# A change to a kernel

A Trainium2 kernel in raw Bass. Each change is traced through the code before it is run; then its result is given, and at the end why.

## The inputs

The reference program's inputs, by name, type and shape:

~~~text
x: float32 [8, 2048, 64]
adj: int32 [2048, 2048]
L0_gnn_W_w: float32 [64, 64]
L0_gnn_W_b: float32 [64]
L0_gnn_a: float32 [128, 2048]
L1_gnn_Wh: float32 [4, 64, 64]
L1_gnn_bh: float32 [4, 64]
L1_gnn_Wo: float32 [64, 256]
L1_gnn_bo: float32 [64]
L1_gnn_gamma: float32 [64]
L1_gnn_beta: float32 [64]
~~~

## The kernel

This version passes the check below. Parts that the changes do not touch are left out, as marked.

~~~python
from contextlib import ExitStack, contextmanager
import concourse.bass as bass
from concourse import mybir
ALU = mybir.AluOpType
ACT = mybir.ActivationFunctionType
AX = mybir.AxisListType
F32 = mybir.dt.float32
F16 = mybir.dt.float16
BF16 = mybir.dt.bfloat16
I32 = mybir.dt.int32
U32 = mybir.dt.uint32
P = 128
B, N, D = 8, 2048, 64
H = 4
NT = N // P
BD = B * D
BANK = 512
MASKED_SCORE = 1e16
EPS = 1e-5
LAYER1 = B * H
INSTANCES = LAYER1 + B
OPERAND_DMAS = 7
def build(nc, x, adj, w0, b0, a, wh, bh, wo, bo, gamma, beta, out):
    ctx = ExitStack()
    with ctx:
        def sb(name, shape, dt):
            return ctx.enter_context(nc.sbuf_tensor(name, shape, dt))
        def dram(name, shape, dt):
            return nc.dram_tensor(name, shape, dt, kind="Internal").ap()
        made = {}
        def sem(name):
            if name not in made:
                made[name] = ctx.enter_context(nc.semaphore(name))
            return made[name]
        h_hi_d = dram("h_hi_d", [INSTANCES * D, N], F16)
        h_lo_d = dram("h_lo_d", [INSTANCES * D, N], F16)
        h_d = dram("h_d", [INSTANCES, P, NT * D], F32)
        cat_d = dram("cat_d", [P, B * NT, H * D], F32)
        out2_d = dram("out2_d", [B, P, NT * D], F32)
        mask = sb("mask", [P, NT * N], BF16)
        xs = sb("xs", [P, B * NT * D], F32)
        x_btc = xs[:, :].rearrange("p (b t c) -> p b t c", b=B, t=NT)
        ident = sb("ident", [P, P], F32)
        ident16 = sb("ident16", [P, P], BF16)
        node_on = sb("node_on", [P, NT], F32)
        w_nat = sb("w_nat", [P, 7 * D], F32)
        w0T2 = sb("w0T2", [P, P], F32)
        whT2 = sb("whT2", [P, H * D], F32)
# ... lines 49 to 56 left out
        q_head = operands[:, 0]
        q_tail = operands[:, 1]
        k_both = operands[:, 2]
        v_rows = sb("v_rows", [P, 2, NT * D], F32)
        scores = sb("scores", [P, 2, N], F32)
        probs = sb("probs", [P, 2, N], F32)
        probsT = sb("probsT", [P, 4, BANK], F32)
        mask_slot = sb("mask_slot", [P, 2, N], BF16)
        outs = sb("outs", [P, 2, NT * D], F32)
        neg_max0 = sb("neg_max0", [P, 2], F32)
        neg_max = sb("neg_max", [P, 2], F32)
        row_sum = sb("row_sum", [P, 2, NT], F32)
        row_inv = sb("row_inv", [P, 2], F32)
        adj_slot = scores[:, :, :].bitcast(I32)
        h_hi = probs[:, :, :].rearrange("p u n -> p (u n)").bitcast(F16)
        h_lo = operands[:, 0:2].rearrange("p a u n -> p (a u n)")
        shifted = k_both[:, 0, 0:2 * BD]
        a_in = v_rows[:, :, :].rearrange("p u n -> p (u n)")
        work = probsT[:, :, :]
        work2 = outs[:, :, :].rearrange("p u n -> p (u n)").rearrange("p (k n) -> p k n", k=4)
        h32 = mask_slot[:, :, :].rearrange("p u n -> p (u n)").bitcast(F32)
        small = sb("small", [P, 4, NT], F32)
        ps = ctx.enter_context(nc.psum_tensor("ps", [P, 8, BANK], F32))
        block = ctx.enter_context(nc.Block())
        def pair(ap):
            return ap.rearrange("p (b c) -> p b c", c=D)
        def attention(first, last, eng, step):
            def head(instance, parity, fresh):
                for t in range(4):
                    def tile(lag, t=t):
                        if t >= lag:
                            return parity, t - lag
                        return None if fresh else (1 - parity, NT + t - lag)
                    step(instance * NT + t, t % 2, instance, t, parity, tile)
            def body(instance, parity):
                with strided(eng, 4, NT, 2) as t:
                    for u in range(2):
                        step(instance * NT + t + u, u, instance, t + u, parity, lambda lag: (parity, t + u - lag))
            head(first, 0, True)
            with strided(eng, first, last - 2, 2) as i:
                for k in range(2):
                    body(i + k, k)
                    head(i + k + 1, 1 - k, False)
            body(last - 2, 0)
            head(last - 1, 1, False)
            body(last - 1, 1)
            for t in range(NT, NT + 3):
                step((last - 1) * NT + t, t % 2, last - 1, None, 1, lambda lag: (1, t - lag) if t - lag < NT else None)
        @contextmanager
        def strided(eng, first, end, by):
            with eng.Fori(first // by, end // by) as i:
                yield i * by
        def col(ap, i, w=1):
            return ap[:, i * w:(i + 1) * w] if isinstance(i, int) else ap[:, bass.ts(i, w)]
        def gate(eng, name):
            eng.sem_inc(sem(f"{name}_gate"), 1)
        def since(eng, s, n):
            if not (isinstance(n, int) and n <= 0):
                eng.wait_ge(s, n)
        def p1_h(u):
            return probs[:, u, 0:2 * H * D].rearrange("p (s n) -> p s n", s=2)
        def p1_hi(u):
            return probs[:, u, 1024:1024 + 256].bitcast(F16).rearrange("p (q n) -> p q n", q=2)
        def p1_lo(u):
            return probs[:, u, 1536:1536 + 256].bitcast(F16).rearrange("p (q n) -> p q n", q=2)
        def p1_x(u):
            return scores[:, u, 0:P]
        def p1_xT(u):
            return scores[:, u, P:2 * P]
        def p2_in(u):
            return scores[:, u, 0:2 * H * D]
        def p2_zT(u):
            return scores[:, u, 512:1024].rearrange("p (k s n) -> p k s n", k=2, s=2)
        def p2_h(u):
            return probs[:, u, 0:2 * D]
        def p2_hi(u):
            return probs[:, u, 128:192].bitcast(F16)
        def p2_lo(u):
            return probs[:, u, 256:320].bitcast(F16)
        f_y, f_c, f_q, f_o = probs[:, 0, 0:1024], probs[:, 0, 1024:2048], probs[:, 1, 0:1024], probs[:, 1, 1024:2048]
        ones16 = k_both[:, 1, 0:P]
        @block.sync
        def _(sp):
# ... lines 140 to 153 left out
            def load_adj(t, u):
                sp.dma_start(adj_slot[:, u, :],
                             adj.rearrange("(p t) m -> p (t m)", t=NT)[:, bass.ts(t, N)]).then_inc(sem(f"adj_loaded{u}"), 16)
# ... lines 157 to 168 left out
            with sp.Fori(0, B) as b:
                with strided(sp, 0, NT // 2, 2) as tp:
                    for u in range(2):
                        k = b * (NT // 2) + tp + u
                        sp.wait_ge(sem("p1_h_copied"), k + 1)
                        for h in range(H):
                            sp.dma_start(h_d[b * H + h][:, bass.ts(tp + u, 2 * D)].rearrange("p (s d) -> p s d", s=2),
                                         p1_h(u)[:, :, h * D:(h + 1) * D]).then_inc(sem(f"p1_stored{u}"), 16)
                        sp.wait_ge(sem("p1_lo"), k + 1)
                        for part, d in ((p1_hi, h_hi_d), (p1_lo, h_lo_d)):
                            for q in range(2):
                                sp.dma_start(d[bass.ds(b * (H * D) + q * P, P), bass.ts(tp + u, 2 * P)],
                                             part(u)[:, q, :]).then_inc(sem(f"p1_stored{u}"), 16)
            for u in range(2):
                sp.wait_ge(sem(f"p1_stored{u}"), 16 * 8 * (B * NT // 4))
            def load(instance, parity):
                s = sem(f"operands{parity}")
                rows_ = bass.ds(instance * D, D) if not isinstance(instance, int) else slice(instance * D, instance * D + D)
                for half in range(2):
                    w = slice(half * D, half * D + D)
                    sp.dma_start(q_head[w, parity, :], h_hi_d[rows_, :]).then_inc(s, 16)
                    sp.dma_start(q_tail[w, parity, :], h_lo_d[rows_, :]).then_inc(s, 16)
                    sp.dma_start(k_both[w, parity, :], (h_lo_d if half else h_hi_d)[rows_, :]).then_inc(s, 16)
                sp.dma_start(v_rows[:, parity, :], h_d[instance]).then_inc(s, 16)
            load(0, 0)
            load(1, 1)
            def finished(i, parity):
                sp.wait_ge(sem("normed"), (i + 1) * NT)
            def serve1(b, h, more):
                i = b * H + h
                finished(i, h % 2)
                sp.dma_start(cat_d[:, bass.ts(b, NT), h * D:(h + 1) * D],
                             outs[:, h % 2, :].rearrange("p (t d) -> p t d", t=NT)).then_inc(sem(f"out_stored{h % 2}"), 16)
                if more:
                    load(i + 2, h % 2)
            with sp.Fori(0, B - 1) as b:
                for h in range(H):
                    serve1(b, h, True)
            for h in range(H):
                serve1(B - 1, h, h < 2)
            for u in range(2):
                sp.wait_ge(sem(f"out_stored{u}"), 16 * (LAYER1 // 2))
            def load_cat(k, u):
                sp.dma_start(p2_in(u), cat_d[:, bass.ts(k, 2), :].rearrange("p t d -> p (t d)")).then_inc(sem(f"p2_in{u}"), 16)
            load_cat(0, 0)
            load_cat(1, 1)
            with strided(sp, 2, B * NT // 2, 2) as k:
                for u in range(2):
                    sp.wait_ge(sem("p2_zT"), k + u - 1)
                    load_cat(k + u, u)
            for u in range(2):
                sp.wait_ge(sem(f"p2_stored{u}"), 16 * 5 * (B * NT // 4))
            load(LAYER1, 0)
            load(LAYER1 + 1, 1)
            def serve2(b, u, more):
                finished(b + LAYER1, u)
                sp.dma_start(out2_d[b], outs[:, u, :]).then_inc(sem(f"out_stored{u}"), 16)
                if more:
                    load(b + LAYER1 + 2, u)
            with strided(sp, 0, B - 2, 2) as b:
                for u in range(2):
                    serve2(b + u, u, True)
            for u in range(2):
                serve2(B - 2 + u, u, False)
            for u in range(2):
                sp.wait_ge(sem(f"out_stored{u}"), 16 * (INSTANCES // 2))
            with sp.Fori(0, B) as b:
                sp.dma_start(f_y, out2_d[b]).then_inc(sem("f_in"), 16)
# ... lines 237 to 240 left out
        def _(pool):
            pool.memset(ident[:, :], 0.0).then_inc(sem("pool_const"), 1)
            pool.memset(node_on[:, :], 1.0).then_inc(sem("pool_const"), 1)
            pool.memset(half_neg[:, :], -0.5).then_inc(sem("pool_const"), 1)
            pool.memset(w0T2[:, :], 0.0).then_inc(sem("w0T2_cleared"), 1)
            pool.memset(shifted[0:1, :], 0.0).then_inc(sem("shift_cleared"), 1)
            pool.wait_ge(sem("pool_const"), 3)
            pool.affine_select(out=ident[:, :], in_=ident[:, :], compare_op=ALU.not_equal, fill=1.0,
                               base=0, pattern=[[-1, P]], channel_multiplier=1).then_inc(sem("pool_const"), 1)
            pool.memset(node_on[0:1, 0:1], 0.0).then_inc(sem("pool_const"), 1)
            pool.wait_ge(sem("pool_const"), 5)
            pool.tensor_copy(ident16[:, :], ident[:, :]).then_inc(sem("pool_const"), 1)
            pool.wait_ge(sem("x_loaded"), 16 * B)
            with strided(pool, 0, NT, 2) as t:
                for u in range(2):
                    pool.wait_ge(sem("xT"), t + u)
                    gate(pool, "pool")
                    pool.tensor_copy(pair(work[:, u, :]), x_btc[:, :, t + u, :]).then_inc(sem("x_staged"), 1)
            with pool.Fori(0, NT) as i:
                pool.wait_ge(sem("a_var"), i + 1)
                pool.tensor_tensor(small[:, 3, 0:B], small[:, 2, 0:B], half_neg[:, 0:B], ALU.pow).then_inc(sem("a_rstd"), 1)
            pool.wait_ge(sem("x1_done"), NT)
            with strided(pool, 0, B * NT // 2, 2) as k:
                for u in range(2):
                    pool.wait_ge(sem("p1_xT"), k + u)
                    gate(pool, "pool")
                    pool.tensor_copy(p1_x(u), col(xs, k + u, P)).then_inc(sem("p1_x"), 1)
            def step(g, u, instance, t, parity, tile):
                if t is None:
                    return
                since(pool, sem("masked1"), g - 1)
                gate(pool, "pool")
                pool.tensor_copy(mask_slot[:, u, :].bitcast(U32), col(mask, t, N).bitcast(U32)).then_inc(sem("mask_staged"), 1)
            pool.wait_ge(sem("mask_ready"), NT)
            attention(0, LAYER1, pool, step)
            with pool.Fori(0, B) as b:
                with strided(pool, 0, NT // 2, 2) as tp:
                    for u in range(2):
                        k = b * (NT // 2) + tp + u
                        pool.wait_ge(sem("p2_h_copied"), k + 1)
                        pool.dma_start(h_d[b + LAYER1][:, bass.ts(tp + u, 2 * D)], p2_h(u)).then_inc(sem(f"p2_stored{u}"), 16)
                        pool.wait_ge(sem("p2_lo"), k + 1)
                        for part, d in ((p2_hi, h_hi_d), (p2_lo, h_lo_d)):
                            for s in range(2):
                                pool.dma_start(d[bass.ds((b + LAYER1) * D, D), bass.ds((tp + u) * (2 * P) + s * P, P)],
                                               part(u)[s * D:(s + 1) * D, :]).then_inc(sem(f"p2_stored{u}"), 16)
            attention(LAYER1, INSTANCES, pool, step)
            with pool.Fori(0, 2 * B) as i:
                pool.wait_ge(sem("f_var"), i + 1)
                pool.tensor_tensor(small[:, 3, :], small[:, 2, :], half_neg[:, :], ALU.pow).then_inc(sem("f_rstd"), 1)
        @block.tensor
        def _(pe):
            pe.wait_ge(sem("pool_const"), 6)
            pe.wait_ge(sem("weights_loaded"), 16 * 10)
            pe.transpose(ps[0:D, 0, 0:D], w_nat[0:D, 0:D], ident[0:D, 0:D])
            for k in range(2):
# ... lines 297 to 327 left out
            with strided(pe, 0, NT // 4, 2) as sweep:
                for u in range(2):
                    pe.wait_ge(sem("neigh_free"), 4 * (sweep + u) + 4)
                    pe.wait_ge(sem("mask_made"), 1)
                    def products(t, hi, lo, start, stop):
                        for j in range(4):
                            m = mask[:, bass.ds(t * N + (sweep + u) * (4 * P) + j * P, P)]
                            pe.matmul(ps[:, 4 * u + j, :], m, hi, start=start, stop=False)
                            last = pe.matmul(ps[:, 4 * u + j, :], m, lo, start=False, stop=stop)
                        return last
# ... lines 338 to 342 left out
                    products(NT - 1, h_hi[:, (NT - 2) * BD:(NT - 1) * BD], h_lo[:, (NT - 2) * BD:(NT - 1) * BD],
                             False, True).then_inc(sem("neigh_ready"), 1)
            pe.wait_ge(sem("x1_done"), NT)
            with strided(pe, 0, B * NT // 2, 2) as k:
                for u in range(2):
                    pe.wait_ge(sem("p1_x"), k + u + 1)
                    pe.wait_ge(sem("p1_xT_copied"), k + u)
                    pe.transpose(ps[:, u, 0:P], p1_x(u), ident[:, :]).then_inc(sem("p1_xT"), 1)
                    pe.wait_ge(sem("p1_xT_copied"), k + u + 1)
                    pe.wait_ge(sem("p1_h_copied"), k + u)
                    for s in range(2):
                        last = pe.matmul(ps[:, 2 + 2 * u + s, 0:H * D], p1_xT(u)[s * D:(s + 1) * D, :],
                                         whT2[s * D:(s + 1) * D, :], start=True, stop=True)
                    last.then_inc(sem("p1_h"), 1)
                    pe.wait_ge(sem("p1_h_copied"), k + u + 1)
                    pe.wait_ge(sem("p1_lo"), k + u)
                    for q in range(2):
                        for s in range(2):
                            last = pe.transpose(ps[:, 6 + u, (2 * q + s) * P:(2 * q + s + 1) * P],
                                                p1_h(u)[:, s, q * P:(q + 1) * P], ident[:, :])
                    last.then_inc(sem("p1_hT"), 1)
            def step(g, u, instance, t, parity, tile):
                def half(c):
                    since(pe, sem(f"masked{c}"), g)
                    for q in range(2):
                        o = ps[:, 2 * c + q, :]
                        w = slice((2 * c + q) * BANK, (2 * c + q + 1) * BANK)
                        k = col(k_both[:, parity], t, P)
                        pe.matmul(o, k, q_head[:, parity, w], start=True, stop=False)
                        last = pe.matmul(o, k, q_tail[:, parity, w], start=False, stop=True)
                    last.then_inc(sem(f"scores{c}"), 1)
                lagged = tile(2)
                def turn(q):
                    bank = 4 + q % 3
                    since(pe, sem(f"turned_copied{(3, 1, 2, 0)[q]}"), g - 1 if q == 3 else g - 2)
                    for j in range(4):
                        c = 4 * q + j
                        last = pe.transpose(ps[:, bank, j * P:(j + 1) * P], probs[:, u, c * P:(c + 1) * P], ident[:, :])
                    last.then_inc(sem(f"turned{q}"), 1)
                def weigh(q, old):
                    pe.wait_ge(sem(f"turned_copied{q}"), g - 1)
                    for j in range(4):
                        c = 4 * q + j
                        last = pe.matmul(ps[:, 7, 0:D], probsT[:, q, j * P:(j + 1) * P],
                                         v_rows[:, old, c * D:(c + 1) * D], start=(c == 0), stop=(c == NT - 1))
                    return last
                if t is not None:
                    if isinstance(t, int) and t == 0:
                        pe.wait_ge(sem(f"operands{parity}"), (instance - parity) * (8 * OPERAND_DMAS) + 16 * OPERAND_DMAS)
                    half(0)
                if lagged:
                    pe.wait_ge(sem("exp_done"), g - 1)
                    turn(0)
                    turn(1)
                    turn(2)
                if t is not None:
                    half(1)
                if lagged:
                    since(pe, sem("normed"), g - 2)
                    weigh(0, lagged[0])
                    turn(3)
                    weigh(1, lagged[0])
                    weigh(2, lagged[0])
                    weigh(3, lagged[0]).then_inc(sem("weighed"), 1)
            attention(0, LAYER1, pe, step)
            with strided(pe, 0, B * NT // 2, 2) as k:
                for u in range(2):
# ... lines 410 to 414 left out
                                                p2_in(u)[:, s * H * D + kk * P:s * H * D + (kk + 1) * P], ident[:, :])
                    last.then_inc(sem("p2_zT"), 1)
                    pe.wait_ge(sem("p2_zT_copied"), k + u + 1)
                    pe.wait_ge(sem("p2_h_copied"), k + u)
                    for s in range(2):
                        for kk in range(2):
                            last = pe.matmul(ps[:, 2 + u, s * D:(s + 1) * D], p2_zT(u)[:, kk, s, :], woT[:, kk, :],
                                             start=(kk == 0), stop=(kk == 1))
                    last.then_inc(sem("p2_h"), 1)
                    pe.wait_ge(sem("p2_h_copied"), k + u + 1)
                    pe.wait_ge(sem("p2_lo"), k + u)
                    pe.transpose(ps[:, 4 + u, 0:P], p2_h(u), ident[:, :]).then_inc(sem("p2_hT"), 1)
            attention(LAYER1, INSTANCES, pe, step)
        @block.scalar
        def _(act):
            act.wait_ge(sem("a_turned"), 4)
            for q in range(4):
                act.copy(aT[:, 4 * q:4 * q + 4, :], ps[:, 2 + q, :].rearrange("p (j n) -> p j n", j=4)).then_inc(sem("a_copied"), 1)
            with strided(act, 0, NT, 2) as t:
                for u in range(2):
                    act.wait_ge(sem("xT"), t + u + 1)
                    act.wait_ge(sem("h_ready"), t + u)
                    act.copy(work2[:, u, :], ps[:, 4 + u, :]).then_inc(sem("xT_copied"), 1)
                    act.wait_ge(sem("h32"), t + u + 1)
                    act.activation(h_hi[:, bass.ts(t + u, BD)], h32[:, u * BD:(u + 1) * BD], ACT.Copy,
                                   scale=node_on[:, bass.ds(t + u, 1)]).then_inc(sem("hi_made"), 1)
            act.wait_ge(sem("hsum_ready"), 1)
            act.copy(hsum[:, :], ps[:, 4, :]).then_inc(sem("hsum_copied"), 1)
            with act.Fori(0, NT) as i:
                act.wait_ge(sem("a_centred"), i + 1)
                act.square(work[:, 3, :], work[:, 2, :]).then_inc(sem("a_squared"), 1)
            with strided(act, 0, B * NT // 2, 2) as k:
                for u in range(2):
                    act.wait_ge(sem("p1_xT"), k + u + 1)
                    act.copy(p1_xT(u), ps[:, u, 0:P]).then_inc(sem("p1_xT_copied"), 1)
                    act.wait_ge(sem("p1_h"), k + u + 1)
                    act.wait_ge(sem(f"p1_stored{u}"), k * 64)
                    act.copy(p1_h(u), ps[:, 2 + 2 * u:4 + 2 * u, 0:H * D]).then_inc(sem("p1_h_copied"), 1)
                    act.wait_ge(sem("p1_hT"), k + u + 1)
                    act.copy(p1_hi(u), ps[:, 6 + u, :].rearrange("p (q n) -> p q n", q=2)).then_inc(sem("p1_hi"), 1)
            def step(g, u, instance, t, parity, tile):
                if tile(1):
                    old, tt = tile(1)
                    act.wait_ge(sem("masked1"), g)
                    since(act, sem("turned3"), g - 2)
                    act.activation(probs[:, 1 - u, :], scores[:, 1 - u, :], ACT.Exp, bias=neg_max[:, 1 - u:2 - u], scale=-1.0,
                                   accum_out=col(row_sum[:, old], tt)).then_inc(sem("exp_done"), 1)
                if tile(2):
                    for q in (0, 2):
                        act.wait_ge(sem(f"turned{q}"), g - 1)
                        since(act, sem("weighed"), g - 2)
                        act.copy(probsT[:, q, :], ps[:, 4 + q % 3, :]).then_inc(sem(f"turned_copied{q}"), 1)
            attention(0, LAYER1, act, step)
            with strided(act, 0, B * NT // 2, 2) as k:
                for u in range(2):
                    act.wait_ge(sem("p2_zT"), k + u + 1)
                    for kk in range(2):
                        last = act.activation(p2_zT(u)[:, kk], ps[:, u, kk * 2 * P:(kk + 1) * 2 * P].rearrange("p (s n) -> p s n", s=2),
                                              ACT.Identity, bias=bh_col[:, kk:kk + 1])
                    last.then_inc(sem("p2_biased"), 1)
                    act.wait_ge(sem("p2_h"), k + u + 1)
                    act.wait_ge(sem(f"p2_stored{u}"), k * 40)
                    act.copy(p2_h(u), ps[:, 2 + u, 0:2 * D]).then_inc(sem("p2_h_copied"), 1)
                    act.wait_ge(sem("p2_hT"), k + u + 1)
                    act.copy(p2_hi(u), ps[:, 4 + u, 0:P]).then_inc(sem("p2_hi"), 1)
            attention(LAYER1, INSTANCES, act, step)
            with act.Fori(0, B) as b:
                for k in range(2):
                    act.wait_ge(sem("f_centred"), 2 * b + k + 1)
                    act.square(f_q, f_c).then_inc(sem("f_squared"), 1)
        @block.vector
        def _(dve):
# ... lines 487 to 548 left out
            with dve.Fori(0, NT) as t:
# ... lines 550 to 552 left out
                m = mask[:, bass.ts(t, N)]
                dve.tensor_scalar(m, m, -1.0, MASKED_SCORE, ALU.add, ALU.mult).then_inc(sem("mask_ready"), 1)
            with strided(dve, 0, B * NT // 2, 2) as k:
                for u in range(2):
                    dve.wait_ge(sem("p1_hi"), k + u + 1)
                    dve.tensor_tensor(p1_lo(u), ps[:, 6 + u, :].rearrange("p (q n) -> p q n", q=2), p1_hi(u), ALU.subtract).then_inc(sem("p1_lo"), 1)
            def step(g, u, instance, t, parity, tile):
                def masked(c):
                    dve.wait_ge(sem(f"scores{c}"), g + 1)
                    if c == 1:
                        dve.wait_ge(sem("masked0"), g + 1)
                    w = slice(c * 2 * BANK, (c + 1) * 2 * BANK)
                    if c == 0:
                        dve.wait_ge(sem("mask_staged"), g + 1)
                        since(dve, sem("exp_done"), g - 1)
                    gate(dve, "dve")
                    start = 3.0e38 if c == 0 else neg_max0[:, u:u + 1]
                    dve.tensor_tensor_reduce(scores[:, u, w], ps[:, 2 * c:2 * c + 2, :].rearrange("p a n -> p (a n)"), mask_slot[:, u, w],
                                             -1.0, start, ALU.add, ALU.min,
                                             (neg_max0 if c == 0 else neg_max)[:, u:u + 1]).then_inc(sem(f"masked{c}"), 1)
                def copy(q):
                    dve.wait_ge(sem(f"turned{q}"), g - 1)
                    since(dve, sem("weighed"), g - 2)
                    dve.tensor_copy(probsT[:, q, :], ps[:, 4 + q % 3, :]).then_inc(sem(f"turned_copied{q}"), 1)
                if t is not None:
                    masked(0)
                if tile(3):
                    old, tt = tile(3)
                    dve.wait_ge(sem("inverse"), g - 2)
                    dve.wait_ge(sem("weighed"), g - 2)
                    if isinstance(tt, int) and tt == 0:
                        since(dve, sem(f"out_stored{parity}"), (instance - parity) * 8)
                    dve.tensor_scalar(col(outs[:, old], tt, D), ps[:, 7, 0:D], row_inv[:, 1 - u:2 - u], None, ALU.mult).then_inc(sem("normed"), 1)
                if tile(2):
                    copy(1)
                if t is not None:
                    masked(1)
                if tile(2):
                    old, tt = tile(2)
                    dve.reciprocal(row_inv[:, u:u + 1], col(row_sum[:, old], tt)).then_inc(sem("inverse"), 1)
                    copy(3)
            attention(0, LAYER1, dve, step)
            with strided(dve, 0, B * NT // 2, 2) as k:
                for u in range(2):
                    dve.wait_ge(sem("p2_biased"), k + u + 1)
                    z = scores[:, u, 512:1024]
                    dve.scalar_tensor_tensor(z, z, 0.2, z, ALU.mult, ALU.max).then_inc(sem("p2_zT_copied"), 1)
                    dve.wait_ge(sem("p2_hi"), k + u + 1)
                    dve.tensor_tensor(p2_lo(u), ps[:, 4 + u, 0:P], p2_hi(u), ALU.subtract).then_inc(sem("p2_lo"), 1)
            attention(LAYER1, INSTANCES, dve, step)
            def grid(ap):
                return ap.rearrange("p (t c) -> p t c", c=D)
            def spread(ap):
                return ap.rearrange("p (t o) -> p t o", o=1).to_broadcast([P, NT, D])
            def row(k):
                return rows[:, k:k + 1, :].to_broadcast([P, NT, D])
# ... lines 609 to 636 left out
_INS = ['x', 'adj', 'L0_gnn_W_w', 'L0_gnn_W_b', 'L0_gnn_a', 'L1_gnn_Wh', 'L1_gnn_bh', 'L1_gnn_Wo', 'L1_gnn_bo',
        'L1_gnn_gamma', 'L1_gnn_beta']
def kernel(**inputs):
# ... lines 640 to 645 left out
    for name in _INS:
        v = _np.ascontiguousarray(inputs[name])
        arrays[f"in_{name}"] = v
        args.append(nc.dram_tensor(f"in_{name}", v.shape, _mybir.dt.from_np(v.dtype), kind="ExternalInput").ap())
    args.append(nc.dram_tensor("out_0", (B, N, D), F32, kind="ExternalOutput").ap())
# ... lines 651 to 654 left out
~~~

## The check

Each version is built for the chip and then run in the instruction-level simulator with its race detector on. The run must end, and the outputs must be finite and agree with the reference within bounds. A version can fail by a data race, a semaphore race, a deadlock, NaN or inf, wrong values, a read of memory that it has not written, or a refusal by the build. The simulator fills memory that was never written with NaN and refuses most reads of bytes that still belong to an earlier tile.

## Change 1, to the kernel above

~~~diff
--- before.py
+++ after.py
@@ -15,11 +15,12 @@
 NT = N // P
 BD = B * D
 BANK = 512
+SCALE = 32768.0
 MASKED_SCORE = 1e16
 EPS = 1e-5
 LAYER1 = B * H
 INSTANCES = LAYER1 + B
-OPERAND_DMAS = 7
+OPERAND_DMAS = 8
 def build(nc, x, adj, w0, b0, a, wh, bh, wo, bo, gamma, beta, out):
     ctx = ExitStack()
     with ctx:
@@ -32,9 +33,14 @@
             if name not in made:
                 made[name] = ctx.enter_context(nc.semaphore(name))
             return made[name]
-        h_hi_d = dram("h_hi_d", [INSTANCES * D, N], F16)
-        h_lo_d = dram("h_lo_d", [INSTANCES * D, N], F16)
-        h_d = dram("h_d", [INSTANCES, P, NT * D], F32)
+        hT_hi_d = dram("hT_hi_d", [LAYER1 * D, N], F16)
+        hT_lo_d = dram("hT_lo_d", [LAYER1 * D, N], F16)
+        h_hi_d = dram("h_hi_d", [P, B * NT, H * D], F16)
+        h_lo_d = dram("h_lo_d", [P, B * NT, H * D], F16)
+        h2T_hi_d = dram("h2T_hi_d", [B * D, N], F16)
+        h2T_lo_d = dram("h2T_lo_d", [B * D, N], F16)
+        h2_hi_d = dram("h2_hi_d", [P, B * NT * D], F16)
+        h2_lo_d = dram("h2_lo_d", [P, B * NT * D], F16)
         cat_d = dram("cat_d", [P, B * NT, H * D], F32)
         out2_d = dram("out2_d", [B, P, NT * D], F32)
         mask = sb("mask", [P, NT * N], BF16)
@@ -42,6 +48,7 @@
         x_btc = xs[:, :].rearrange("p (b t c) -> p b t c", b=B, t=NT)
         ident = sb("ident", [P, P], F32)
         ident16 = sb("ident16", [P, P], BF16)
+        ident_h = sb("ident_h", [P, P], F16)
         node_on = sb("node_on", [P, NT], F32)
         w_nat = sb("w_nat", [P, 7 * D], F32)
         w0T2 = sb("w0T2", [P, P], F32)
@@ -57,10 +64,12 @@
         q_head = operands[:, 0]
         q_tail = operands[:, 1]
         k_both = operands[:, 2]
-        v_rows = sb("v_rows", [P, 2, NT * D], F32)
+        v_parts = sb("v_parts", [P, 2, 2, NT * D], F16)
+        v_hi, v_lo = v_parts[:, 0], v_parts[:, 1]
         scores = sb("scores", [P, 2, N], F32)
         probs = sb("probs", [P, 2, N], F32)
-        probsT = sb("probsT", [P, 4, BANK], F32)
+        probsT = sb("probsT", [P, 2, 4, BANK], F16)
+        probsT_hi, probsT_lo = probsT[:, 0], probsT[:, 1]
         mask_slot = sb("mask_slot", [P, 2, N], BF16)
         outs = sb("outs", [P, 2, NT * D], F32)
         neg_max0 = sb("neg_max0", [P, 2], F32)
@@ -71,8 +80,8 @@
         h_hi = probs[:, :, :].rearrange("p u n -> p (u n)").bitcast(F16)
         h_lo = operands[:, 0:2].rearrange("p a u n -> p (a u n)")
         shifted = k_both[:, 0, 0:2 * BD]
-        a_in = v_rows[:, :, :].rearrange("p u n -> p (u n)")
-        work = probsT[:, :, :]
+        a_in = v_parts[:, :, :, :].rearrange("p a u n -> p (a u n)").bitcast(F32)
+        work = probsT[:, :, :, :].rearrange("p a k n -> p (a k n)").bitcast(F32).rearrange("p (k n) -> p k n", k=4)
         work2 = outs[:, :, :].rearrange("p u n -> p (u n)").rearrange("p (k n) -> p k n", k=4)
         h32 = mask_slot[:, :, :].rearrange("p u n -> p (u n)").bitcast(F32)
         small = sb("small", [P, 4, NT], F32)
@@ -113,12 +122,16 @@
         def since(eng, s, n):
             if not (isinstance(n, int) and n <= 0):
                 eng.wait_ge(s, n)
-        def p1_h(u):
-            return probs[:, u, 0:2 * H * D].rearrange("p (s n) -> p s n", s=2)
+        def part16(u, at, n):
+            return probs[:, u, at // 2:(at + n) // 2].bitcast(F16)
         def p1_hi(u):
-            return probs[:, u, 1024:1024 + 256].bitcast(F16).rearrange("p (q n) -> p q n", q=2)
+            return part16(u, 0, 512)
         def p1_lo(u):
-            return probs[:, u, 1536:1536 + 256].bitcast(F16).rearrange("p (q n) -> p q n", q=2)
+            return part16(u, 512, 512)
+        def p1_hiT(u):
+            return part16(u, 1024, 512)
+        def p1_loT(u):
+            return part16(u, 1536, 512)
         def p1_x(u):
             return scores[:, u, 0:P]
         def p1_xT(u):
@@ -127,12 +140,16 @@
             return scores[:, u, 0:2 * H * D]
         def p2_zT(u):
             return scores[:, u, 512:1024].rearrange("p (k s n) -> p k s n", k=2, s=2)
-        def p2_h(u):
-            return probs[:, u, 0:2 * D]
         def p2_hi(u):
-            return probs[:, u, 128:192].bitcast(F16)
+            return part16(u, 0, P)
         def p2_lo(u):
-            return probs[:, u, 256:320].bitcast(F16)
+            return part16(u, P, P)
+        def p2_hiT(u):
+            return part16(u, 2 * P, P)
+        def p2_loT(u):
+            return part16(u, 3 * P, P)
+        def ps16(bank, at, n):
+            return ps[:, bank, at // 2:(at + n) // 2].bitcast(F16)
         f_y, f_c, f_q, f_o = probs[:, 0, 0:1024], probs[:, 0, 1024:2048], probs[:, 1, 0:1024], probs[:, 1, 1024:2048]
         ones16 = k_both[:, 1, 0:P]
         @block.sync
@@ -170,28 +187,37 @@
                 with strided(sp, 0, NT // 2, 2) as tp:
                     for u in range(2):
                         k = b * (NT // 2) + tp + u
-                        sp.wait_ge(sem("p1_h_copied"), k + 1)
-                        for h in range(H):
-                            sp.dma_start(h_d[b * H + h][:, bass.ts(tp + u, 2 * D)].rearrange("p (s d) -> p s d", s=2),
-                                         p1_h(u)[:, :, h * D:(h + 1) * D]).then_inc(sem(f"p1_stored{u}"), 16)
                         sp.wait_ge(sem("p1_lo"), k + 1)
                         for part, d in ((p1_hi, h_hi_d), (p1_lo, h_lo_d)):
-                            for q in range(2):
-                                sp.dma_start(d[bass.ds(b * (H * D) + q * P, P), bass.ts(tp + u, 2 * P)],
-                                             part(u)[:, q, :]).then_inc(sem(f"p1_stored{u}"), 16)
+                            sp.dma_start(d[:, bass.ts(k, 2), :],
+                                         part(u).rearrange("p (s n) -> p s n", s=2)).then_inc(sem(f"p1_stored{u}"), 16)
+                        sp.wait_ge(sem("p1_hiT"), k + 1)
+                        sp.wait_ge(sem("p1_loT"), k + 1)
+                        for part, d in ((p1_hiT, hT_hi_d), (p1_loT, hT_lo_d)):
+                            sp.dma_start(d[bass.ts(b, H * D), bass.ts(tp + u, 2 * P)].rearrange("(q p) n -> p q n", q=2),
+                                         part(u).rearrange("p (q n) -> p q n", q=2)).then_inc(sem(f"p1_stored{u}"), 16)
             for u in range(2):
-                sp.wait_ge(sem(f"p1_stored{u}"), 16 * 8 * (B * NT // 4))
-            def load(instance, parity):
+                sp.wait_ge(sem(f"p1_stored{u}"), 16 * 4 * (B * NT // 4))
+            def load(instance, parity, hT_hi, hT_lo, h_hi_rows, h_lo_rows):
                 s = sem(f"operands{parity}")
-                rows_ = bass.ds(instance * D, D) if not isinstance(instance, int) else slice(instance * D, instance * D + D)
+                rows_ = slice(instance * D, instance * D + D) if isinstance(instance, int) else bass.ts(instance, D)
                 for half in range(2):
                     w = slice(half * D, half * D + D)
-                    sp.dma_start(q_head[w, parity, :], h_hi_d[rows_, :]).then_inc(s, 16)
-                    sp.dma_start(q_tail[w, parity, :], h_lo_d[rows_, :]).then_inc(s, 16)
-                    sp.dma_start(k_both[w, parity, :], (h_lo_d if half else h_hi_d)[rows_, :]).then_inc(s, 16)
-                sp.dma_start(v_rows[:, parity, :], h_d[instance]).then_inc(s, 16)
-            load(0, 0)
-            load(1, 1)
+                    sp.dma_start(q_head[w, parity, :], hT_hi[rows_, :]).then_inc(s, 16)
+                    sp.dma_start(q_tail[w, parity, :], hT_lo[rows_, :]).then_inc(s, 16)
+                    sp.dma_start(k_both[w, parity, :], (hT_lo if half else hT_hi)[rows_, :]).then_inc(s, 16)
+                for v, d in ((v_hi, h_hi_rows), (v_lo, h_lo_rows)):
+                    sp.dma_start(v[:, parity, :].rearrange("p (t d) -> p t d", t=NT), d).then_inc(s, 16)
+            def load1(b, h):
+                load(b * H + h, h % 2, hT_hi_d, hT_lo_d,
+                     h_hi_d[:, tiles(b), h * D:(h + 1) * D], h_lo_d[:, tiles(b), h * D:(h + 1) * D])
+            def load2(b, parity):
+                load(b, parity, h2T_hi_d, h2T_lo_d,
+                     *(col(d, b, NT * D).rearrange("p (t d) -> p t d", t=NT) for d in (h2_hi_d, h2_lo_d)))
+            def tiles(b):
+                return slice(b * NT, (b + 1) * NT) if isinstance(b, int) else bass.ts(b, NT)
+            load1(0, 0)
+            load1(0, 1)
             def finished(i, parity):
                 sp.wait_ge(sem("normed"), (i + 1) * NT)
             def serve1(b, h, more):
@@ -200,7 +226,7 @@
                 sp.dma_start(cat_d[:, bass.ts(b, NT), h * D:(h + 1) * D],
                              outs[:, h % 2, :].rearrange("p (t d) -> p t d", t=NT)).then_inc(sem(f"out_stored{h % 2}"), 16)
                 if more:
-                    load(i + 2, h % 2)
+                    load1(b + h // 2, (h + 2) % H)
             with sp.Fori(0, B - 1) as b:
                 for h in range(H):
                     serve1(b, h, True)
@@ -217,14 +243,14 @@
                     sp.wait_ge(sem("p2_zT"), k + u - 1)
                     load_cat(k + u, u)
             for u in range(2):
-                sp.wait_ge(sem(f"p2_stored{u}"), 16 * 5 * (B * NT // 4))
-            load(LAYER1, 0)
-            load(LAYER1 + 1, 1)
+                sp.wait_ge(sem(f"p2_stored{u}"), 16 * 6 * (B * NT // 4))
+            load2(0, 0)
+            load2(1, 1)
             def serve2(b, u, more):
                 finished(b + LAYER1, u)
                 sp.dma_start(out2_d[b], outs[:, u, :]).then_inc(sem(f"out_stored{u}"), 16)
                 if more:
-                    load(b + LAYER1 + 2, u)
+                    load2(b + 2, u)
             with strided(sp, 0, B - 2, 2) as b:
                 for u in range(2):
                     serve2(b + u, u, True)
@@ -250,6 +276,7 @@
             pool.memset(node_on[0:1, 0:1], 0.0).then_inc(sem("pool_const"), 1)
             pool.wait_ge(sem("pool_const"), 5)
             pool.tensor_copy(ident16[:, :], ident[:, :]).then_inc(sem("pool_const"), 1)
+            pool.tensor_copy(ident_h[:, :], ident[:, :]).then_inc(sem("pool_const"), 1)
             pool.wait_ge(sem("x_loaded"), 16 * B)
             with strided(pool, 0, NT, 2) as t:
                 for u in range(2):
@@ -269,20 +296,21 @@
                 if t is None:
                     return
                 since(pool, sem("masked1"), g - 1)
-                gate(pool, "pool")
-                pool.tensor_copy(mask_slot[:, u, :].bitcast(U32), col(mask, t, N).bitcast(U32)).then_inc(sem("mask_staged"), 1)
+                pool.dma_start(mask_slot[:, u, :], col(mask, t, N)).then_inc(sem(f"mask_staged{u}"), 16)
             pool.wait_ge(sem("mask_ready"), NT)
             attention(0, LAYER1, pool, step)
             with pool.Fori(0, B) as b:
                 with strided(pool, 0, NT // 2, 2) as tp:
                     for u in range(2):
                         k = b * (NT // 2) + tp + u
-                        pool.wait_ge(sem("p2_h_copied"), k + 1)
-                        pool.dma_start(h_d[b + LAYER1][:, bass.ts(tp + u, 2 * D)], p2_h(u)).then_inc(sem(f"p2_stored{u}"), 16)
                         pool.wait_ge(sem("p2_lo"), k + 1)
-                        for part, d in ((p2_hi, h_hi_d), (p2_lo, h_lo_d)):
+                        for part, d in ((p2_hi, h2_hi_d), (p2_lo, h2_lo_d)):
+                            pool.dma_start(d[:, bass.ts(k, 2 * D)], part(u)).then_inc(sem(f"p2_stored{u}"), 16)
+                        pool.wait_ge(sem("p2_hiT"), k + 1)
+                        pool.wait_ge(sem("p2_loT"), k + 1)
+                        for part, d in ((p2_hiT, h2T_hi_d), (p2_loT, h2T_lo_d)):
                             for s in range(2):
-                                pool.dma_start(d[bass.ds((b + LAYER1) * D, D), bass.ds((tp + u) * (2 * P) + s * P, P)],
+                                pool.dma_start(d[bass.ts(b, D), bass.ds((tp + u) * (2 * P) + s * P, P)],
                                                part(u)[s * D:(s + 1) * D, :]).then_inc(sem(f"p2_stored{u}"), 16)
             attention(LAYER1, INSTANCES, pool, step)
             with pool.Fori(0, 2 * B) as i:
@@ -290,7 +318,7 @@
                 pool.tensor_tensor(small[:, 3, :], small[:, 2, :], half_neg[:, :], ALU.pow).then_inc(sem("f_rstd"), 1)
         @block.tensor
         def _(pe):
-            pe.wait_ge(sem("pool_const"), 6)
+            pe.wait_ge(sem("pool_const"), 7)
             pe.wait_ge(sem("weights_loaded"), 16 * 10)
             pe.transpose(ps[0:D, 0, 0:D], w_nat[0:D, 0:D], ident[0:D, 0:D])
             for k in range(2):
@@ -349,17 +377,16 @@
                     pe.wait_ge(sem("p1_xT_copied"), k + u)
                     pe.transpose(ps[:, u, 0:P], p1_x(u), ident[:, :]).then_inc(sem("p1_xT"), 1)
                     pe.wait_ge(sem("p1_xT_copied"), k + u + 1)
-                    pe.wait_ge(sem("p1_h_copied"), k + u)
                     for s in range(2):
                         last = pe.matmul(ps[:, 2 + 2 * u + s, 0:H * D], p1_xT(u)[s * D:(s + 1) * D, :],
                                          whT2[s * D:(s + 1) * D, :], start=True, stop=True)
                     last.then_inc(sem("p1_h"), 1)
-                    pe.wait_ge(sem("p1_h_copied"), k + u + 1)
-                    pe.wait_ge(sem("p1_lo"), k + u)
-                    for q in range(2):
-                        for s in range(2):
-                            last = pe.transpose(ps[:, 6 + u, (2 * q + s) * P:(2 * q + s + 1) * P],
-                                                p1_h(u)[:, s, q * P:(q + 1) * P], ident[:, :])
+                    pe.wait_ge(sem("p1_lo"), k + u + 1)
+                    for part, half in ((p1_hi, 0), (p1_lo, 1)):
+                        for q in range(2):
+                            for s in range(2):
+                                last = pe.transpose(ps16(6 + u, half * 512 + (2 * q + s) * P, P),
+                                                    part(u)[:, s * H * D + q * P:s * H * D + (q + 1) * P], ident_h[:, :])
                     last.then_inc(sem("p1_hT"), 1)
             def step(g, u, instance, t, parity, tile):
                 def half(c):
@@ -374,17 +401,19 @@
                 lagged = tile(2)
                 def turn(q):
                     bank = 4 + q % 3
-                    since(pe, sem(f"turned_copied{(3, 1, 2, 0)[q]}"), g - 1 if q == 3 else g - 2)
+                    since(pe, sem(f"part_lo{(3, 1, 2, 0)[q]}"), g - 1 if q == 3 else g - 2)
                     for j in range(4):
                         c = 4 * q + j
                         last = pe.transpose(ps[:, bank, j * P:(j + 1) * P], probs[:, u, c * P:(c + 1) * P], ident[:, :])
                     last.then_inc(sem(f"turned{q}"), 1)
                 def weigh(q, old):
-                    pe.wait_ge(sem(f"turned_copied{q}"), g - 1)
+                    pe.wait_ge(sem(f"part_lo{q}"), g - 1)
                     for j in range(4):
                         c = 4 * q + j
-                        last = pe.matmul(ps[:, 7, 0:D], probsT[:, q, j * P:(j + 1) * P],
-                                         v_rows[:, old, c * D:(c + 1) * D], start=(c == 0), stop=(c == NT - 1))
+                        w, v = slice(j * P, (j + 1) * P), slice(c * D, (c + 1) * D)
+                        pe.matmul(ps[:, 7, 0:D], probsT_hi[:, q, w], v_hi[:, old, v], start=(c == 0), stop=False)
+                        pe.matmul(ps[:, 7, 0:D], probsT_hi[:, q, w], v_lo[:, old, v], start=False, stop=False)
+                        last = pe.matmul(ps[:, 7, 0:D], probsT_lo[:, q, w], v_hi[:, old, v], start=False, stop=(c == NT - 1))
                     return last
                 if t is not None:
                     if isinstance(t, int) and t == 0:
@@ -415,15 +444,14 @@
                                                 p2_in(u)[:, s * H * D + kk * P:s * H * D + (kk + 1) * P], ident[:, :])
                     last.then_inc(sem("p2_zT"), 1)
                     pe.wait_ge(sem("p2_zT_copied"), k + u + 1)
-                    pe.wait_ge(sem("p2_h_copied"), k + u)
                     for s in range(2):
                         for kk in range(2):
                             last = pe.matmul(ps[:, 2 + u, s * D:(s + 1) * D], p2_zT(u)[:, kk, s, :], woT[:, kk, :],
                                              start=(kk == 0), stop=(kk == 1))
                     last.then_inc(sem("p2_h"), 1)
-                    pe.wait_ge(sem("p2_h_copied"), k + u + 1)
-                    pe.wait_ge(sem("p2_lo"), k + u)
-                    pe.transpose(ps[:, 4 + u, 0:P], p2_h(u), ident[:, :]).then_inc(sem("p2_hT"), 1)
+                    pe.wait_ge(sem("p2_lo"), k + u + 1)
+                    pe.transpose(ps16(4 + u, 0, P), p2_hi(u), ident_h[:, :])
+                    pe.transpose(ps16(4 + u, P, P), p2_lo(u), ident_h[:, :]).then_inc(sem("p2_hT"), 1)
             attention(LAYER1, INSTANCES, pe, step)
         @block.scalar
         def _(act):
@@ -448,10 +476,10 @@
                     act.wait_ge(sem("p1_xT"), k + u + 1)
                     act.copy(p1_xT(u), ps[:, u, 0:P]).then_inc(sem("p1_xT_copied"), 1)
                     act.wait_ge(sem("p1_h"), k + u + 1)
-                    act.wait_ge(sem(f"p1_stored{u}"), k * 64)
-                    act.copy(p1_h(u), ps[:, 2 + 2 * u:4 + 2 * u, 0:H * D]).then_inc(sem("p1_h_copied"), 1)
+                    act.wait_ge(sem(f"p1_stored{u}"), k * 32)
+                    act.copy(p1_hi(u).rearrange("p (s n) -> p s n", s=2), ps[:, 2 + 2 * u:4 + 2 * u, 0:H * D]).then_inc(sem("p1_hi"), 1)
                     act.wait_ge(sem("p1_hT"), k + u + 1)
-                    act.copy(p1_hi(u), ps[:, 6 + u, :].rearrange("p (q n) -> p q n", q=2)).then_inc(sem("p1_hi"), 1)
+                    act.copy(p1_hiT(u), ps16(6 + u, 0, 512)).then_inc(sem("p1_hiT"), 1)
             def step(g, u, instance, t, parity, tile):
                 if tile(1):
                     old, tt = tile(1)
@@ -460,10 +488,10 @@
                     act.activation(probs[:, 1 - u, :], scores[:, 1 - u, :], ACT.Exp, bias=neg_max[:, 1 - u:2 - u], scale=-1.0,
                                    accum_out=col(row_sum[:, old], tt)).then_inc(sem("exp_done"), 1)
                 if tile(2):
-                    for q in (0, 2):
+                    for q in range(4):
                         act.wait_ge(sem(f"turned{q}"), g - 1)
                         since(act, sem("weighed"), g - 2)
-                        act.copy(probsT[:, q, :], ps[:, 4 + q % 3, :]).then_inc(sem(f"turned_copied{q}"), 1)
+                        act.activation(probsT_hi[:, q, :], ps[:, 4 + q % 3, :], ACT.Copy, scale=SCALE).then_inc(sem(f"part_hi{q}"), 1)
             attention(0, LAYER1, act, step)
             with strided(act, 0, B * NT // 2, 2) as k:
                 for u in range(2):
@@ -473,10 +501,10 @@
                                               ACT.Identity, bias=bh_col[:, kk:kk + 1])
                     last.then_inc(sem("p2_biased"), 1)
                     act.wait_ge(sem("p2_h"), k + u + 1)
-                    act.wait_ge(sem(f"p2_stored{u}"), k * 40)
-                    act.copy(p2_h(u), ps[:, 2 + u, 0:2 * D]).then_inc(sem("p2_h_copied"), 1)
+                    act.wait_ge(sem(f"p2_stored{u}"), k * 48)
+                    act.copy(p2_hi(u), ps[:, 2 + u, 0:2 * D]).then_inc(sem("p2_hi"), 1)
                     act.wait_ge(sem("p2_hT"), k + u + 1)
-                    act.copy(p2_hi(u), ps[:, 4 + u, 0:P]).then_inc(sem("p2_hi"), 1)
+                    act.copy(p2_hiT(u), ps16(4 + u, 0, P)).then_inc(sem("p2_hiT"), 1)
             attention(LAYER1, INSTANCES, act, step)
             with act.Fori(0, B) as b:
                 for k in range(2):
@@ -555,7 +583,10 @@
             with strided(dve, 0, B * NT // 2, 2) as k:
                 for u in range(2):
                     dve.wait_ge(sem("p1_hi"), k + u + 1)
-                    dve.tensor_tensor(p1_lo(u), ps[:, 6 + u, :].rearrange("p (q n) -> p q n", q=2), p1_hi(u), ALU.subtract).then_inc(sem("p1_lo"), 1)
+                    dve.tensor_tensor(p1_lo(u).rearrange("p (s n) -> p s n", s=2), ps[:, 2 + 2 * u:4 + 2 * u, 0:H * D],
+                                      p1_hi(u).rearrange("p (s n) -> p s n", s=2), ALU.subtract).then_inc(sem("p1_lo"), 1)
+                    dve.wait_ge(sem("p1_hT"), k + u + 1)
+                    dve.tensor_copy(p1_loT(u), ps16(6 + u, 512, 512)).then_inc(sem("p1_loT"), 1)
             def step(g, u, instance, t, parity, tile):
                 def masked(c):
                     dve.wait_ge(sem(f"scores{c}"), g + 1)
@@ -563,17 +594,18 @@
                         dve.wait_ge(sem("masked0"), g + 1)
                     w = slice(c * 2 * BANK, (c + 1) * 2 * BANK)
                     if c == 0:
-                        dve.wait_ge(sem("mask_staged"), g + 1)
+                        dve.wait_ge(sem(f"mask_staged{u}"), (g - u) * 8 + 16)
                         since(dve, sem("exp_done"), g - 1)
                     gate(dve, "dve")
                     start = 3.0e38 if c == 0 else neg_max0[:, u:u + 1]
                     dve.tensor_tensor_reduce(scores[:, u, w], ps[:, 2 * c:2 * c + 2, :].rearrange("p a n -> p (a n)"), mask_slot[:, u, w],
                                              -1.0, start, ALU.add, ALU.min,
                                              (neg_max0 if c == 0 else neg_max)[:, u:u + 1]).then_inc(sem(f"masked{c}"), 1)
-                def copy(q):
-                    dve.wait_ge(sem(f"turned{q}"), g - 1)
+                def remainder(q):
+                    dve.wait_ge(sem(f"part_hi{q}"), g - 1)
                     since(dve, sem("weighed"), g - 2)
-                    dve.tensor_copy(probsT[:, q, :], ps[:, 4 + q % 3, :]).then_inc(sem(f"turned_copied{q}"), 1)
+                    dve.scalar_tensor_tensor(probsT_lo[:, q, :], ps[:, 4 + q % 3, :], SCALE, probsT_hi[:, q, :],
+                                             ALU.mult, ALU.subtract).then_inc(sem(f"part_lo{q}"), 1)
                 if t is not None:
                     masked(0)
                 if tile(3):
@@ -582,15 +614,17 @@
                     dve.wait_ge(sem("weighed"), g - 2)
                     if isinstance(tt, int) and tt == 0:
                         since(dve, sem(f"out_stored{parity}"), (instance - parity) * 8)
-                    dve.tensor_scalar(col(outs[:, old], tt, D), ps[:, 7, 0:D], row_inv[:, 1 - u:2 - u], None, ALU.mult).then_inc(sem("normed"), 1)
+                    dve.tensor_scalar(col(outs[:, old], tt, D), ps[:, 7, 0:D], row_inv[:, 1 - u:2 - u], 1.0 / SCALE, ALU.mult, ALU.mult).then_inc(sem("normed"), 1)
                 if tile(2):
-                    copy(1)
+                    remainder(0)
+                    remainder(1)
                 if t is not None:
                     masked(1)
                 if tile(2):
                     old, tt = tile(2)
                     dve.reciprocal(row_inv[:, u:u + 1], col(row_sum[:, old], tt)).then_inc(sem("inverse"), 1)
-                    copy(3)
+                    remainder(2)
+                    remainder(3)
             attention(0, LAYER1, dve, step)
             with strided(dve, 0, B * NT // 2, 2) as k:
                 for u in range(2):
@@ -598,7 +632,9 @@
                     z = scores[:, u, 512:1024]
                     dve.scalar_tensor_tensor(z, z, 0.2, z, ALU.mult, ALU.max).then_inc(sem("p2_zT_copied"), 1)
                     dve.wait_ge(sem("p2_hi"), k + u + 1)
-                    dve.tensor_tensor(p2_lo(u), ps[:, 4 + u, 0:P], p2_hi(u), ALU.subtract).then_inc(sem("p2_lo"), 1)
+                    dve.tensor_tensor(p2_lo(u), ps[:, 2 + u, 0:2 * D], p2_hi(u), ALU.subtract).then_inc(sem("p2_lo"), 1)
+                    dve.wait_ge(sem("p2_hT"), k + u + 1)
+                    dve.tensor_copy(p2_loT(u), ps16(4 + u, P, P)).then_inc(sem("p2_loT"), 1)
             attention(LAYER1, INSTANCES, dve, step)
             def grid(ap):
                 return ap.rearrange("p (t c) -> p t c", c=D)
~~~

### Trace

1. Hunks in order.
- `SCALE`; `OPERAND_DMAS` 7 to 8.
- DRAM: eight F16 tensors replace `h_hi_d`, `h_lo_d`, `h_d`.
- New `ident_h` F16; `v_parts` and `probsT` become F16 with the same byte totals; `a_in`, `work` become bitcast views.
- `part16`, `p1_*`, `p2_*` views in `probs`; `ps16` F16 view of a PSUM bank.
- SP: p1 stores 8 to 4 DMAs, waits on `p1_hiT`, `p1_loT`; `load1`/`load2`; `p2_stored` 5 to 6.
- Pool: `ident_h` copy; mask staging becomes a DMA on `mask_staged{u}`; p2 stores.
- PE: `pool_const` 7; p1 drops two `p1_h_copied` waits, eight F16 transposes into bank 6+u; `turn`/`weigh` use `part_lo`; three matmuls per chunk; p2 likewise into bank 4+u.
- ACT: `p1_hi` from banks 2+2u.., `p1_hiT` from `ps16(6+u,0,512)`; `part_hi` for four q; p2 copies.
- DVE: `p1_lo`, new `p1_loT` from `ps16(6+u,512,512)`; `remainder`; 1/SCALE; `p2_loT`.

2. Counts. `pool_const`: three memsets, `affine_select`, one memset, two copies = 7. The `ident_h` copy reads `ident` after `wait_ge(pool_const, 5)`, and its neighbour writes a different tensor. `load` issues 6+2 = 8 DMAs; the PE wait for instance 2 is 2*64+128 = 256, two loads of 128. `p1_stored{u}` gains 64 per use: at loop k=2 ACT needs 64 = one use; the final value is 16*4*32 = 2048. `p2_stored{u}` gains 2+4 = 6 DMAs = 96 per use, and k*48 at k=2 is 96. All agree.

3. Layout. `part16(u,1536,512)` ends at fp32 column 1024 of 2048. `ps16(6+u,512,512)` covers fp32 columns 256..511, the upper half of the same 2 KiB bank whose lower half is `ps16(6+u,0,512)`. The F16 transposes write runs of 128 elements from even offsets. The Trainium skill, "PSUM — Partial Sum Buffer", says transposes write the input dtype and land correctly for aligned, even, unit-step runs. `load1(b + h // 2, (h + 2) % H)`: h=0 gives (b,2), h=1 (b,3), h=2 (b+1,0), h=3 (b+1,1); each is instance i+2 with parity h%2. For b=7 only h<2 loads, in range. SBUF growth is 256 B for `ident_h`.

4. Do the removed `p1_h_copied` waits leave banks 2+2u.. open? For trip j=k+u the PE matmul overwrites banks read by ACT and DVE at trip j-2. PE passed `wait_ge(p1_lo, j)` in trip j-1, so DVE finished trip j-1's subtract, which followed `p1_hi`. DVE's read of these banks follows `wait_ge(p1_hi, j+1)`, so ACT and DVE take turns there. Closed.

5. Is bank 6+u overwritten while still read? PE transposes at trip j follow `p1_lo >= j+1`, which follows `p1_hi >= j+1`. ACT's `p1_hi` copy follows `p1_stored{u} >= k*32`, and those stores were issued after `p1_hiT` and `p1_loT` of trip j-2. For k=2,u=0: 64 needs all four DMAs of trip 0, two of them behind both waits. That chain orders it, and also protects the SBUF rewrites of `p1_loT(u)`.

6. Are the two readers of bank 6+u kept apart? Before the change, DVE read bank 6+u only after `p1_hi`, the ACT copy out of that bank. Now:
- ACT: `act.wait_ge(sem("p1_hT"), k + u + 1)`, `act.copy(p1_hiT(u), ps16(6 + u, 0, 512))`.
- DVE: `dve.wait_ge(sem("p1_hT"), k + u + 1)`, `dve.tensor_copy(p1_loT(u), ps16(6 + u, 512, 512))`.
Trip 0: ACT has finished `p1_hi`, DVE has finished `p1_lo` (PE waited for it). Both sit at `p1_hT >= 1`. The last transpose raises it, and both engines read bank 6 on all 128 partitions. DVE never waits on `p1_hiT`, ACT never on `p1_loT`; only SP waits on them. The Trainium skill, "PSUM — Partial Sum Buffer", states that two different engines on one bank and quadrant collide, a ScalarE read with a VectorE read included, and at disjoint columns too. Trip 1 repeats it on bank 7, trip 63 on bank 7. This is an unordered bank conflict, present on every trip.

7. p2 has the same shape: `act.copy(p2_hiT(u), ps16(4 + u, 0, P))` and `dve.tensor_copy(p2_loT(u), ps16(4 + u, P, P))` both wait only on `p2_hT >= k+u+1`. A second instance of the conflict, met later.

8. Attention banks. `remainder(q)` waits on `part_hi{q}`, so DVE reads bank 4+q%3 after ACT. `turn(0)` waits on `part_lo3`, `turn(3)` on `part_lo0 >= g-1`, and each implies the ACT read before it. Deadlock? At step g, PE `half(1)` needs `masked1 >= g`, from DVE step g-1, done. `weigh(0)` needs DVE `remainder(0)`, behind `masked(0)` (needs `half(0)`) and `normed` (needs `weighed >= g-2`). `remainder(2)` sits behind `masked(1)`, which needs `half(1)`, issued before any `weigh`. ACT q=3 needs `turned3`, which needs `part_lo0`, already reachable. No cycle.

9. `mask_staged{u}`. DVE waits (g-u)*8+16: g=0 16, g=1 16, g=2 32, g=639 gives 638*8+16 = 5120 = 320 DMAs. Could a later DMA fill the count early? The DMA for g+2 is issued after `masked1 >= g+1`, the end of step g's read, so one DMA per slot is in flight. Layer 2 starts at g=512 with 256 DMAs done per slot and a wait for 4112, the 257th. The DMA is BF16 to BF16 within SBUF, after `mask_ready >= NT`. The first write over the `h32` alias is preceded by `x1_done`; those DVE lines are left out.

10. `inverse`. Removing `copy(1)` removes DVE's wait on `turned1`. The `reciprocal` reads `row_sum` written by the Exp; `remainder(0)` waits on `part_hi0 >= g-1`, which follows `turned0`, which follows PE's `exp_done >= g-1`. Ordered through semaphores.

11. Range. Probabilities are at most 1, so `probsT_hi` is at most 32768, below the F16 maximum of 65504. `row_sum` is unscaled, and the product is multiplied by 1/SCALE once. The dropped lo×lo term is about 2^-22 relative. `remainder` takes one PSUM input and writes SBUF, both legal.

12. Weighing. Counts, indices and the attention chain hold, with no deadlock or overflow. The new fault is step 6: ACT and DVE are released by the same `p1_hT` increment onto PSUM bank 6 at the first p1 trip, with nothing ordering them on any schedule; step 7 repeats it later. Both accesses are reads of disjoint bytes, so the doubt is whether the detector reports a read-read bank conflict; a refusal of the F16 PSUM view at build is a smaller possibility. The forecast is a PSUM bank conflict in the p1 stage.

Verdict before the run: it fails with a data race (chance of passing: 27 in 100).

### Result

The version failed with a data race.

~~~text
PsumBankConflict: PSUM bank conflict (core 0): Activation READ(ps) and the earlier DVE READ(ps) both use PSUM bank 6, partitions 0-31, and nothing orders them: the earlier instruction is DVE instruction #313 and engine Activation is only synchronized with DVE instructions through #312.
Prior Instruction I-7642 : DVE TensorCopy wait:S[p1_hT]>=R[DVE_tmp_7637] out=[dt.float16@probs_set+1536:[[8192, 128], [1, 512]]] in=[dt.float16@ps_set+6656:[[8192, 128], [1, 512]]]  update:S[p1_loT]++1
Current Instruction I-5981 : ACT TensorCopy wait:S[p1_hT]>=R[Activation_tmp_5971] out=[dt.float16@probs_set+1024:[[8192, 128], [1, 512]]] in=[dt.float16@ps_set+6144:[[8192, 128], [1, 512]]]  update:S[p1_hiT]++1
~~~

## Trying a fix

Step 6 found this: DVE #313 is the `p1_loT` copy, Activation's read of bank 6 is the `p1_hiT` copy, and Activation is synchronized only through #312. DVE must follow `p1_hiT`, whose order ACT already supplies; step 7's p2 pair needs `p2_hiT` likewise.

~~~diff
--- before.py
+++ after.py
@@ -586,5 +586,5 @@
                     dve.tensor_tensor(p1_lo(u).rearrange("p (s n) -> p s n", s=2), ps[:, 2 + 2 * u:4 + 2 * u, 0:H * D],
                                       p1_hi(u).rearrange("p (s n) -> p s n", s=2), ALU.subtract).then_inc(sem("p1_lo"), 1)
-                    dve.wait_ge(sem("p1_hT"), k + u + 1)
+                    dve.wait_ge(sem("p1_hiT"), k + u + 1)
                     dve.tensor_copy(p1_loT(u), ps16(6 + u, 512, 512)).then_inc(sem("p1_loT"), 1)
             def step(g, u, instance, t, parity, tile):
@@ -634,5 +634,5 @@
                     dve.wait_ge(sem("p2_hi"), k + u + 1)
                     dve.tensor_tensor(p2_lo(u), ps[:, 2 + u, 0:2 * D], p2_hi(u), ALU.subtract).then_inc(sem("p2_lo"), 1)
-                    dve.wait_ge(sem("p2_hT"), k + u + 1)
+                    dve.wait_ge(sem("p2_hiT"), k + u + 1)
                     dve.tensor_copy(p2_loT(u), ps16(4 + u, P, P)).then_inc(sem("p2_loT"), 1)
             attention(LAYER1, INSTANCES, dve, step)
~~~

Each ACT copy waits for the transposes and raises `p1_hiT` or `p2_hiT` once per trip, so the count `k + u + 1` holds and DVE reads after both PE and ACT. ACT's copy needs nothing from DVE's later copy, so no cycle arises. No space changes. The remaining risk lies in code the first stop hid: the mask DMAs, the attention split, the p2 stage and the final bounds; their traced counts and bank orders agree. Chance of passing: 83 in 100.

The patched version passed the check.

The pass confirms both waits together: the bank 6 report is gone, and the attention and p2 stages also met the check. It does not prove the p2 hunk alone, and the patched version was not run on a chip. The patch cures the fault, since DVE's copies now follow ACT's. It gives up only the overlap of two reads in one bank, which is the conflict itself.

## Why change 1 failed

The rule comes from the Trainium skill, "PSUM — Partial Sum Buffer": two engines must not use one bank and quadrant at once, read against read and disjoint columns included. That page reports error 1004 and mostly wrong data for colliding readers, so the outputs could be wrong on a chip too.

In the passing kernel DVE read the bank only after `dve.wait_ge(sem("p1_hi"), k + u + 1)`, the completion of ACT's copy out of it.

The trace in hindsight. Step 6 decided the case, with the rule that the message reports. The result settles both doubts of step 12: the detector does report a read-against-read conflict on disjoint bytes, and the build accepts the F16 view `ps16`. The `h32` remark in step 9 rested on left-out DVE lines, as it said. Steps 8 to 11 concern stages that the failing run did not reach; the patched version ran through them and passed, which agrees with their orders, counts and range. The second conflict, in step 7, was mended in the same patch, so no run showed it alone.

To carry over. When a change splits the evacuation of one PSUM bank between ScalarE and VectorE within the same 32-partition quadrant, check that one reader is ordered after the other's completion, directly or through a chain of waits; a shared wait on the producer alone lets them be in the bank together, even at disjoint columns.
